# Adjacency-masked cosine attention with linear projection, residual and layer normalization

A Trainium2 kernel in raw Bass, and a series of changes to it. Each change is traced through the code, then its result is given.

The kernel splits 4096 rows into eight blocks of 512 and uses the symmetry of the cosine matrix: one unit computes the exponentials of block pair (I, J), and a tensor-engine transpose supplies (J, I). Four far units and the first near group are unrolled, a loop of six trips runs the middle near groups, and the last group is unrolled again with the output stage mixed in. Sync loads adjacency tiles into a ring of seven `raw` slots; vector transposes and masks them with Pool's help, scalar evaluates tanh and exp and copies blocks of `v` into `vJ` and `vI`, and the tensor engine forms cosines in fp16 halves and aggregates into `accD` and `accX`. The projected features `v` carry a column of ones, so the row sums come out of the same aggregation in `acc`. Ordering between engines is by explicit semaphores, and most of their counts in a unit are computed from its `g`, `pairs`, `group`, `turn` and `vI`.

## The reference

~~~python
import numpy as np
import jax
import jax.numpy as jnp
def _softmax(x, axis=-1):
    return jax.nn.softmax(x, axis=axis)
def _gelu(x):
    return jax.nn.gelu(x, approximate=True)
def _silu(x):
    return jax.nn.silu(x)
def _sigmoid(x):
    return jax.nn.sigmoid(x)
def _layernorm(x, axis=-1, eps=1e-05):
    m = jnp.mean(x, axis=axis, keepdims=True)
    v = jnp.var(x, axis=axis, keepdims=True)
    return (x - m) / jnp.sqrt(v + eps)
def _scatter_add(tgt, idx, src, axis=0):
    return tgt.at[idx].add(src)
def _segment_sum(src, seg, n):
    return jax.ops.segment_sum(src, seg, n)
kernel_name = 'mk_adj_resnorm_d1_adj_r2_68ea5c'
def setup_inputs(seed: int=0):
    np.random.seed(seed)
    _w = jnp.asarray
    def _rec_inputs():
        import jax
        import jax.numpy as jnp
        _gk = jax.random.key(seed)
        x = -0.0005207 + 1.001 * jax.random.normal(jax.random.fold_in(_gk, 1), (4096, 128), jnp.float32)
        _a = jax.random.bernoulli(jax.random.fold_in(_gk, 2), 0.000976562, (4096, 4096))
        _a = jnp.logical_or(_a, jnp.eye(4096, dtype=bool))
        _af = _a.astype(jnp.float32)
        adj = _af
        return (x, adj)
    x, adj = _rec_inputs()
    def _L0_gnn_setup():
        import jax, jax.numpy as jnp
        import numpy as np
        N = 4096
        D_IN = 128
        D_OUT = 128
        key = jax.random.key(seed)
        k_x, k_a, k_w, k_bias = jax.random.split(key, 4)
        x = jax.random.normal(k_x, (N, D_IN), dtype=jnp.float32)
        A_shape = jax.random.randint(k_a, (N, N), 0, 2).astype(jnp.float32)
        A_shape = A_shape.at[jnp.arange(N), jnp.arange(N)].set(1.0)
        lim = 1.0 / np.sqrt(D_IN)
        W = jax.random.uniform(k_w, (D_OUT, D_IN), jnp.float32, -lim, lim)
        bias = jax.random.uniform(k_bias, (D_OUT,), jnp.float32, -lim, lim)
        b = jnp.ones((1,), dtype=jnp.float32)
        return {'x': x, 'A_shape': A_shape, 'W': W, 'bias': bias, 'b': b}
    _L0_gnn_all = _L0_gnn_setup()
    _L0_gnn_in = {k: v for k, v in _L0_gnn_all.items() if k in ('W', 'bias', 'b')}
    del _L0_gnn_all
    return {'x': x, 'adj': adj, 'L0_gnn_W': _L0_gnn_in['W'], 'L0_gnn_bias': _L0_gnn_in['bias'], 'L0_gnn_b': _L0_gnn_in['b']}
def reference(x, adj, L0_gnn_W, L0_gnn_bias, L0_gnn_b):
    import jax
    import jax.numpy as jnp
    def _L0_gnn_ref(x, A_shape, W, bias, b):
        import jax, jax.numpy as jnp
        import numpy as np
        N = 4096
        D_IN = 128
        D_OUT = 128
        y = jnp.linalg.norm(x, axis=-1, keepdims=True)
        A = x @ x.T / (y @ y.T)
        A = A * b
        A = jnp.tanh(A / 8.0) * 8.0
        A = jnp.exp(A) * A_shape
        A = A / jnp.sum(A, axis=-1, keepdims=True)
        x = A @ x
        return x @ W.T + bias
    x = _layernorm(x + _L0_gnn_ref(x, adj, L0_gnn_W, L0_gnn_bias, L0_gnn_b), axis=-1)
    return x
_drawn_inputs = setup_inputs
def setup_inputs(seed=0):
    import zlib
    import numpy as np
    out = dict(_drawn_inputs(seed))
    spreads = {}
    factors = {}
    for name, (base, spread) in spreads.items():
        noise = np.random.default_rng([zlib.crc32(name.encode()), seed]).standard_normal(out[name].shape)
        drawn = base * np.exp(spread * noise) if base else spread * noise
        out[name] = jnp.asarray(drawn.astype(out[name].dtype))
    for name, factor in factors.items():
        out[name] = (out[name] * factor).astype(out[name].dtype)
    return out
~~~

## The kernel

This version passes the check below.

~~~python
import concourse.bass as bass
from concourse import mybir
from contextlib import ExitStack
def adj_attention_layernorm(nc, x, adj, w, bias, b, out):
    fp32 = mybir.dt.float32
    fp16 = mybir.dt.float16
    ALU = mybir.AluOpType
    ACT = mybir.ActivationFunctionType
    AX = mybir.AxisListType
    N, D = x.shape
    P = 128
    Q = 32
    B = 512
    NB = N // B
    C = B // P
    NC = N // P
    F = D - 1
    SPLIT = 2.0 ** 12
    EPS = 1e-5
    WARM = 28
    NEAR = 3
    UNITS = 1 + NEAR
    FAR = NB // 2
    ABLK = 1 + 2 * NEAR
    RING = ABLK
    LOAD = 16 * (P // Q)
    ctx = ExitStack()
    with ctx:
        def sb(name, shape, dt=fp32):
            return ctx.enter_context(nc.sbuf_tensor(name, shape, dt))
        def pb(name, shape, dt=fp32):
            return ctx.enter_context(nc.psum_tensor(name, shape, dt))
        def sem(name):
            return ctx.enter_context(nc.semaphore(name))
        xrow = sb("xrow", [P, NC, D])
        xs = sb("xs", [P, NC, D])
        xhi = sb("xhi", [P, NC, P], fp16)
        xlo = sb("xlo", [P, NC, P], fp16)
        v = sb("v", [P, NC, D])
        acc = sb("acc", [P, N])
        raw = [sb(f"raw{s}", [P, B // Q, P]) for s in range(RING)]
        dT = [sb(f"dT{s}", [P, C, B]) for s in range(2)]
        xT = [sb(f"xT{s}", [P, C, B]) for s in range(2)]
        E = [sb(f"E{s}", [P, C, B]) for s in range(2)]
        vJ = [sb(f"vJ{s}", [P, C, D]) for s in range(2)]
        vI = sb("vI", [P, C, D])
        xsT = [sb(f"xsT{s}", [P, B]) for s in range(2)]
        ident = sb("ident", [P, P])
        restore = sb("restore", [P, D + 1])
        wrow = sb("wrow", [P, P])
        wcT = sb("wcT", [P, P])
        wsum = sb("wsum", [P, 1])
        wmean = sb("wmean", [P, 1])
        bcol = sb("bcol", [P, 1])
        scale = sb("scale", [P, 1])
        biasb = sb("biasb", [P, D])
        ssq = sb("ssq", [P, NC])
        root = sb("root", [P, NC])
        nrm = sb("nrm", [P, NC])
        quo = sb("quo", [P, NC])
        rn = sb("rn", [P, NC])
        vn = sb("vn", [P, NC])
        rs = sb("rs", [P, NC])
        var = sb("var", [P, NC])
        std = sb("std", [P, NC])
        rstd = sb("rstd", [P, NC])
        xmean = sb("xmean", [P, NC])
        epsc = sb("epsc", [P, 1])
        warm = sb("warm", [P, 3])
        y = xs
        squares = [t[:, :, :].rearrange("p c n -> p (c n)").rearrange("p (j c n) -> p j c n", c=C, n=D)
                   for t in (dT[0], dT[1])]
        junk = sb("junk", [P, C, D])
        S = pb("S", [P, C, B])
        ET = [pb(f"ET{s}", [P, B]) for s in range(2)]
        accD = pb("accD", [P, B])
        accX = pb("accX", [P, B])
        s_x = [sem(f"s_x{k}") for k in range(N // B // 2)]
        s_raw = [sem(f"s_raw{s}") for s in range(RING)]
        s_vJ = [sem(f"s_vJ{s}") for s in range(2)]
        s_out = sem("s_out")
        s_w = sem("s_w")
        s_b = sem("s_b")
        s_bias = sem("s_bias")
        s_const = sem("s_const")
        s_id = sem("s_id")
        s_sq = sem("s_sq")
        s_ssq = sem("s_ssq")
        s_root = sem("s_root")
        s_eps = sem("s_eps")
        s_warm = sem("s_warm")
        s_nrm = sem("s_nrm")
        s_xs = sem("s_xs")
        s_wT = sem("s_wT")
        s_wc = sem("s_wc")
        s_xT = sem("s_xT")
        s_hi = sem("s_hi")
        s_cpT = sem("s_cpT")
        s_loV = sem("s_loV")
        s_loP = sem("s_loP")
        s_z = sem("s_z")
        s_v = sem("s_v")
        s_S = sem("s_S")
        s_tanh = sem("s_tanh")
        s_E = sem("s_E")
        s_tr = sem("s_tr")
        s_ET = sem("s_ET")
        s_dmV = sem("s_dmV")
        s_dmP = sem("s_dmP")
        s_xm = sem("s_xm")
        s_dagg = sem("s_dagg")
        s_xagg = sem("s_xagg")
        s_addD = sem("s_addD")
        s_addX = sem("s_addX")
        s_vI = sem("s_vI")
        s_scale = sem("s_scale")
        s_xb = sem("s_xb")
        s_xmean = sem("s_xmean")
        s_xc = sem("s_xc")
        s_fT = sem("s_fT")
        s_rs = sem("s_rs")
        s_y = sem("s_y")
        s_ssy = sem("s_ssy")
        s_std = sem("s_std")
        s_rstd = sem("s_rstd")
        s_o = sem("s_o")
        s_o_end = sem("s_o_end")
        block = ctx.enter_context(nc.Block())
        def block_of(J):
            return slice(C * J, C * J + C)
        def bc(t, J, n):
            return t[:, block_of(J)].unsqueeze(2).to_broadcast([P, C, n])
        def pairs_of(t, first, last):
            return t[:, :].rearrange("p (h j c) -> p h j c", h=2, c=C)[:, :, first:last, :]
        ring_uses = [0] * RING
        far_raw = []
        for k in range(2 * FAR):
            ring_uses[(k - 1) % RING] += 1
            far_raw.append(((k - 1) % RING, LOAD * ring_uses[(k - 1) % RING], k))
        def far_unit(k):
            return dict(g=k, I=k, J=k + FAR, pair=True, pairs=k + 1, group=k, opens=True, closes=True, slot=k % 2, turn=k // 2,
                        raw=far_raw[2 * k:2 * k + 2], new_I=True, vI=k + 1, early=k < 2)
        def near_unit(I, u, J=None):
            first = 2 * u - 1 if u else 0
            return dict(g=FAR + UNITS * I + u, I=I, J=J if J is not None else (I + u) & (NB - 1) if u else I, pair=u > 0,
                        pairs=FAR + NEAR * I + u, group=FAR + I, opens=u == 0, closes=u == NEAR, slot=u % 2,
                        turn=FAR // 2 + UNITS // 2 * I + u // 2,
                        raw=[(s, (I + ring_uses[s] + 1) * LOAD, 2 * FAR + ABLK * I + s)
                             for s in range(first, first + (2 if u else 1))],
                        new_I=u == 1, vI=FAR + I + 1, early=False)
        straight = [far_unit(k) for k in range(FAR)] + [near_unit(0, u) for u in range(UNITS)]
        last = [near_unit(NB - 1, u) for u in range(UNITS)]
        def place_of(t):
            return t["g"] if isinstance(t["g"], int) and t["g"] < FAR + UNITS else None
        def last_place_of(t):
            return t["g"] - last[0]["g"] if isinstance(t["g"], int) and t["g"] >= last[0]["g"] else None
        FINAL = [NEAR + u for u in range(UNITS)] + [0, 1, NB - 1, 2]
        EARLY = UNITS
        early_chunks = slice(C * FINAL[0], C * FINAL[EARLY - 1] + C)
        def final_of(n):
            half = 1 if n < EARLY else n % 2
            return S[:, 2 * half:2 * half + 2, 0:2 * (D + 2)].rearrange("p a (c n) -> p a c n", c=2)
        x_pairs = xrow[:, :, :].rearrange("p (h j c) d -> p h j c d", h=2, c=C)
        def projection_of(k, h):
            return S[:, 2 + h, :] if k else ET[h][:, :]
        def pair_squares(k):
            return squares[k // 2][:, 2 * (k % 2):2 * (k % 2) + 2]
        def run(engine, step):
            for k, t in enumerate(straight):
                step(t, straight[k - 1] if k >= 1 else None, straight[k - 2] if k >= 2 else None)
            J_regs = [engine.alloc_register(f"J{u}") for u in range(1, UNITS)]
            with engine.Fori(1, NB - 1) as I:
                J = [I]
                for u in range(1, UNITS):
                    engine.reg_alu(J_regs[u - 1], I, u, ALU.add)
                    engine.reg_alu(J_regs[u - 1], J_regs[u - 1], NB - 1, ALU.bitwise_and)
                    J.append(engine.snap(J_regs[u - 1], min_val=0, max_val=NB - 1))
                line = [near_unit(I - 1, UNITS - 2), near_unit(I - 1, UNITS - 1)] + \
                       [near_unit(I, u, J[u]) for u in range(UNITS)]
                for k in range(2, len(line)):
                    step(line[k], line[k - 1], line[k - 2])
            line = [near_unit(NB - 2, UNITS - 2), near_unit(NB - 2, UNITS - 1)] + last
            for k in range(2, len(line)):
                step(line[k], line[k - 1], line[k - 2])
        @block.sync
        def _(sp):
            def load_x(k):
                for J in (k, k + FAR):
                    for q in range(P // Q):
                        src = x[J * B + P * q:J * B + P * q + P, :].rearrange("(c r) d -> r c d", r=Q)
                        sp.dma_start(xrow[Q * q:Q * q + Q, block_of(J), :], src).then_inc(s_x[k], 16)
            sp.dma_start(wrow[:, :], w[:, :]).then_inc(s_w, 16)
            load_x(0)
            load_x(1)
            sp.dma_start(bcol[:, :], b.rearrange("(o n) -> o n", o=1).to_broadcast([P, 1])).then_inc(s_b, 16)
            def load(place, rows, cols):
                slot, _, before = place
                if not isinstance(before, int) or before >= RING:
                    sp.wait_ge(s_tr, before - RING + 1)
                for q in range(P // Q):
                    src = adj[bass.ds(rows * B, B), bass.ds(cols * B + P * q, P)]
                    sp.dma_start(raw[slot][Q * q:Q * q + Q, :, :], src.rearrange("(i r) n -> r i n", r=Q)) \
                        .then_inc(s_raw[slot], 16)
            def step(t, p1, p2):
                if place_of(t) in (FAR - 1, FAR, FAR + 1):
                    sp.wait_ge(s_vI, 16 * (place_of(t) - 1))
                load(t["raw"][0], t["I"], t["J"])
                if t["pair"]:
                    load(t["raw"][1], t["J"], t["I"])
                if place_of(t) == 0:
                    sp.dma_start(biasb[:, :], bias.rearrange("(o n) -> o n", o=1).to_broadcast([P, D])) \
                        .then_inc(s_bias, 16)
                    for k in range(2, FAR):
                        load_x(k)
            run(sp, step)
            for n, J in enumerate(FINAL):
                if n < NB - 1:
                    sp.wait_ge(s_o, n + 1)
                else:
                    sp.wait_ge(s_o_end, 1)
                for q in range(P // Q):
                    dst = out[J * B + P * q:J * B + P * q + P, :].rearrange("(c r) d -> r c d", r=Q)
                    sp.dma_start(dst, y[Q * q:Q * q + Q, block_of(J), :]).then_inc(s_out, 16)
            sp.wait_ge(s_out, LOAD * NB)
        @block.gpsimd
        def _(pool):
            nc.gpsimd.memset(ident[:, :], 0.0).then_inc(s_id, 1)
            nc.gpsimd.memset(restore[:, :], 0.0).then_inc(s_id, 1)
            pool.wait_ge(s_id, 2)
            nc.gpsimd.affine_select(out=ident[:, :], in_=ident[:, :], compare_op=ALU.not_equal, fill=1.0, base=0,
                                    pattern=[[-1, P]], channel_multiplier=1).then_inc(s_id, 1)
            nc.gpsimd.affine_select(out=restore[:, 0:F], in_=restore[:, 0:F], compare_op=ALU.not_equal, fill=1.0,
                                    base=0, pattern=[[-1, F]], channel_multiplier=1).then_inc(s_id, 1)
            nc.gpsimd.memset(restore[:, F:D], -1.0).then_inc(s_id, 1)
            pool.wait_ge(s_id, 5)
            nc.gpsimd.affine_select(out=restore[:, F:D], in_=restore[:, F:D], compare_op=ALU.not_equal, fill=0.0,
                                    base=-F, pattern=[[0, 1]], channel_multiplier=1).then_inc(s_id, 1)
            nc.gpsimd.affine_select(out=restore[:, D:D + 1], in_=restore[:, D:D + 1], compare_op=ALU.not_equal,
                                    fill=1.0, base=-F, pattern=[[0, 1]], channel_multiplier=1).then_inc(s_id, 1)
            nc.gpsimd.memset(v[:, :, F:D], 1.0).then_inc(s_const, 1)
            nc.gpsimd.memset(acc[:, :], 0.0).then_inc(s_const, 1)
            def lower_part(k):
                pool.wait_ge(s_cpT, 2 * k + 2)
                rows = block_of(k + FAR)
                nc.gpsimd.tensor_tensor(xlo[:, rows, :].rearrange("p c n -> p (c n)"), xsT[1][:, :],
                                        xhi[:, rows, :].rearrange("p c n -> p (c n)"), ALU.subtract) \
                    .then_inc(s_loP, 1)
            def scaled(k):
                pool.wait_ge(s_nrm, 5 * min(k, 2) + 5)
                for J in (k, k + FAR):
                    nc.gpsimd.tensor_tensor(xs[:, block_of(J), :], xrow[:, block_of(J), :], bc(rn, J, D), ALU.mult) \
                        .then_inc(s_xs, 1)
            scaled(1)
            def step(t, p1, p2):
                if place_of(t) is not None and 1 <= place_of(t) < FAR - 1:
                    scaled(place_of(t) + 1)
                pool.wait_ge(s_tr, t["raw"][0][2] + 1)
                pool.wait_ge(s_E, t["g"] * 2 + 2)
                for c in range(C // 2, C):
                    nc.gpsimd.tensor_tensor(dT[t["slot"]][:, c, :], E[t["slot"]][:, c, :], dT[t["slot"]][:, c, :],
                                            ALU.mult).then_inc(s_dmP, 1)
                k = place_of(t)
                if k is not None and k < FAR:
                    if k + 1 < FAR:
                        lower_part(k + 1)
                    pool.wait_ge(s_xs, 2 * k + 2)
                    if k == 0:
                        pool.wait_ge(s_bias, 16)
                    for J in (k, k + FAR):
                        part = xrow[:, block_of(J), :]
                        nc.gpsimd.tensor_tensor(part, part, biasb[:, :].unsqueeze(1).to_broadcast([P, C, D]),
                                                ALU.add).then_inc(s_xb, 1)
                elif k is not None:
                    for n, J in enumerate((k - FAR, k)):
                        pool.wait_ge(s_xmean, 2 * (k - FAR) + n + 1)
                        part = xrow[:, block_of(J), :]
                        nc.gpsimd.tensor_tensor(part, part, bc(xmean, J, D), ALU.subtract).then_inc(s_xc, 1)
            run(pool, step)
            for n, J in enumerate(FINAL[:-1]):
                pool.wait_ge(s_rstd, 1 if n < EARLY else n - EARLY + 2)
                nc.gpsimd.tensor_tensor(y[:, block_of(J), :], y[:, block_of(J), :], bc(rstd, J, D), ALU.mult) \
                    .then_inc(s_o, 1)
        @block.scalar
        def _(act):
            act.wait_ge(s_eps, 1)
            def table_of(func, n):
                nc.scalar.activation(warm[:, n:n + 1], epsc[:, :], func).then_inc(s_warm, 1)
            table_of(ACT.Sqrt, 0)
            def squared(k):
                act.wait_ge(s_x[k], 2 * LOAD)
                nc.scalar.activation(pair_squares(k), x_pairs[:, :, k], ACT.Square).then_inc(s_sq, 1)
            def rooted(first, last):
                act.wait_ge(s_ssq, last)
                nc.scalar.activation(pairs_of(root, first, last), pairs_of(ssq, first, last), ACT.Sqrt) \
                    .then_inc(s_root, 1)
            squared(0)
            rooted(0, 1)
            squared(1)
            def operands(k):
                for h in range(2):
                    act.wait_ge(s_xT, 2 * k + h + 1)
                    nc.scalar.activation(xhi[:, block_of(k + FAR * h), :].rearrange("p c n -> p (c n)"),
                                         S[:, h, :], ACT.Copy).then_inc(s_hi, 1)
                    if k >= 1 and h == 0:
                        act.wait_ge(s_z, 2 * k)
                        act.wait_ge(s_loV, k + 1)
                        if k >= 2:
                            act.wait_ge(s_loP, k - 1)
                    nc.scalar.activation(xsT[h][:, :], S[:, h, :], ACT.Copy).then_inc(s_cpT, 1)
            operands(0)
            rooted(1, 2)
            act.wait_ge(s_b, 16)
            nc.scalar.activation(scale[:, :], bcol[:, :], ACT.Copy, scale=1.0 / (8.0 * SPLIT * SPLIT)) \
                .then_inc(s_scale, 1)
            table_of(ACT.Tanh, 1)
            act.wait_ge(s_scale, 1)
            act.wait_ge(s_const, 2)
            def copy_v(dst, blk, s_done):
                act.dma_start(dst[:, :, :], v[:, bass.ds(blk * C, C), :]).then_inc(s_done, 16)
            def step(t, p1, p2):
                if p1 is not None and p1["new_I"]:
                    if not isinstance(p1["pairs"], int) or p1["pairs"] > 1:
                        act.wait_ge(s_xagg, p1["pairs"] - 1)
                    copy_v(vI, p1["I"], s_vI)
                k = place_of(t)
                if k is not None and k < FAR:
                    act.wait_ge(s_v, 2 * k + 2)
                if not t["early"]:
                    act.wait_ge(s_dagg, p2["g"] + 1)
                copy_v(vJ[t["slot"]], t["J"], s_vJ[t["slot"]])
                for h in range(2):
                    half = S[:, 2 * h:2 * h + 2, :]
                    act.wait_ge(s_S, t["g"] * 2 + (h + 1))
                    nc.scalar.activation(half, half, ACT.Tanh, scale=scale[:, :]).then_inc(s_tanh, 1)
                    if h == 0 and not t["early"]:
                        act.wait_ge(s_dmV, p2["g"] * 2 + 2)
                        act.wait_ge(s_dmP, p2["g"] * 2 + 2)
                        act.wait_ge(s_ET, p2["pairs"] * C)
                    act.wait_ge(s_tanh, t["g"] * 2 + (h + 1))
                    nc.scalar.activation(E[t["slot"]][:, 2 * h:2 * h + 2, :], half, ACT.Exp, scale=8.0) \
                        .then_inc(s_E, 1)
                if k == 0:
                    squared(2)
                    squared(3)
                if k is not None and k + 1 < FAR:
                    operands(k + 1)
                if k == 0:
                    rooted(2, FAR)
                    table_of(ACT.Tanh, 2)
                if k is not None and k >= FAR:
                    for n, J in enumerate((k - FAR, k)):
                        before = 2 * (k - FAR) + n
                        act.wait_ge(s_xb, before + 1)
                        if before >= 1:
                            act.wait_ge(s_xmean, before)
                        for m in range(C * J, C * J + C):
                            done = nc.scalar.activation(junk[:, m % C, :], xrow[:, m, :], ACT.Copy, scale=1.0 / D,
                                                        accum_out=xmean[:, m:m + 1])
                        done.then_inc(s_xmean, 1)
                if last_place_of(t) is not None:
                    variance(last_place_of(t))
            def variance(n):
                if n == 0:
                    act.wait_ge(s_xmean, NB)
                else:
                    act.wait_ge(s_ssy, n)
                act.wait_ge(s_y, n + 1)
                for m in range(C * FINAL[n], C * FINAL[n] + C):
                    done = nc.scalar.activation(junk[:, m % C, :], y[:, m, :], ACT.Square, accum_out=var[:, m:m + 1])
                done.then_inc(s_ssy, 1)
            def deviation(n, chunks):
                act.wait_ge(s_ssy, n + 1)
                nc.scalar.activation(std[:, chunks], var[:, chunks], ACT.Sqrt, scale=1.0 / D, bias=epsc[:, :]) \
                    .then_inc(s_std, 1)
            run(act, step)
            deviation(EARLY - 1, early_chunks)
            for n in range(EARLY, NB):
                variance(n)
                deviation(n, block_of(FINAL[n]))
        @block.vector
        def _(dve):
            def summed(k):
                dve.wait_ge(s_sq, k + 1)
                nc.vector.tensor_reduce(pairs_of(ssq, k, k + 1)[:, :, 0], pair_squares(k), axis=AX.X, op=ALU.add) \
                    .then_inc(s_ssq, 1)
            def norms(first, last):
                part = lambda t: pairs_of(t, first, last)
                n = 5 * first
                dve.wait_ge(s_root, first + 1)
                nc.vector.reciprocal(part(quo), part(root)).then_inc(s_nrm, 1)
                dve.wait_ge(s_nrm, n + 1)
                nc.vector.tensor_tensor(part(quo), part(quo), part(ssq), ALU.mult).then_inc(s_nrm, 1)
                dve.wait_ge(s_nrm, n + 2)
                nc.vector.tensor_tensor(part(quo), part(quo), part(root), ALU.add).then_inc(s_nrm, 1)
                dve.wait_ge(s_nrm, n + 3)
                nc.vector.tensor_scalar(part(vn), part(quo), 0.5 / SPLIT, None, ALU.mult).then_inc(s_nrm, 1)
                dve.wait_ge(s_nrm, n + 4)
                nc.vector.reciprocal(part(rn), part(vn)).then_inc(s_nrm, 1)
            def lower_part(k, h=0):
                dve.wait_ge(s_cpT, 2 * k + h + 1)
                rows = block_of(k + FAR * h)
                nc.vector.tensor_tensor(xlo[:, rows, :].rearrange("p c n -> p (c n)"), xsT[h][:, :],
                                        xhi[:, rows, :].rearrange("p c n -> p (c n)"), ALU.subtract) \
                    .then_inc(s_loV, 1)
            def projected(k):
                for h in range(2):
                    J = k + FAR * h
                    dve.wait_ge(s_z, 2 * k + h + 1)
                    nc.vector.tensor_tensor(v[:, block_of(J), 0:F],
                                            projection_of(k, h).rearrange("p (c n) -> p c n", n=D)[:, :, 0:F],
                                            bc(vn, J, F), ALU.mult).then_inc(s_v, 1)
            nc.vector.memset(epsc[:, :], EPS).then_inc(s_eps, 1)
            dve.wait_ge(s_wT, 1)
            nc.vector.tensor_reduce(wsum[:, :], accD[:, 0:P], axis=AX.X, op=ALU.add).then_inc(s_wc, 1)
            dve.wait_ge(s_wc, 1)
            nc.vector.tensor_scalar(wmean[:, :], wsum[:, :], 1.0 / D, None, ALU.mult).then_inc(s_wc, 1)
            dve.wait_ge(s_wc, 2)
            nc.vector.tensor_scalar(wcT[:, :], accD[:, 0:P], wmean[:, 0:1], None, ALU.subtract).then_inc(s_wc, 1)
            summed(0)
            norms(0, 1)
            dve.wait_ge(s_nrm, 5)
            for J in (0, FAR):
                nc.vector.tensor_tensor(xs[:, block_of(J), :], xrow[:, block_of(J), :], bc(rn, J, D), ALU.mult) \
                    .then_inc(s_xs, 1)
            summed(1)
            lower_part(0)
            lower_part(0, 1)
            norms(1, 2)
            projected(0)
            dve.wait_ge(s_const, 2)
            def transposes(place, dst):
                slot, arrived, _ = place
                dve.wait_ge(s_raw[slot], arrived)
                nc.vector.transpose(dst[:, :, :].rearrange("p c (k q r) -> p c q k r", q=P // Q, r=Q),
                                    raw[slot][:, :, :].rearrange("p i (c r) -> p c i r", r=Q)).then_inc(s_tr, 1)
            def add(total, rows, done):
                part = acc[:, bass.ds(rows * B, B)]
                nc.vector.tensor_tensor(part, total[:, :], part, ALU.add).then_inc(done, 1)
            def add_d(p):
                dve.wait_ge(s_dagg, p["g"] + 1)
                dve.wait_ge(s_addX, p["pairs"] - 1)
                if not isinstance(p["group"], int) or p["group"] > 0:
                    dve.wait_ge(s_addD, p["group"])
                add(accD, p["I"], s_addD)
            def add_x(p):
                dve.wait_ge(s_xagg, p["pairs"])
                if not isinstance(p["pairs"], int) or p["pairs"] > 1:
                    dve.wait_ge(s_addX, p["pairs"] - 1)
                    dve.wait_ge(s_addD, p["group"])
                add(accX, p["J"], s_addX)
            def adds(p):
                if p["closes"]:
                    add_d(p)
                if p["pair"]:
                    add_x(p)
            def residual(n):
                J = FINAL[n]
                sums = final_of(n)[:, :, :, D]
                if n == 0:
                    dve.wait_ge(s_xc, NB)
                dve.wait_ge(s_fT, n + 1)
                nc.vector.reciprocal(rs[:, block_of(J)].rearrange("p (a c) -> p a c", a=2), sums).then_inc(s_rs, 1)
                dve.wait_ge(s_rs, n + 1)
                for c in range(C):
                    m = C * J + c
                    done = nc.vector.scalar_tensor_tensor(y[:, m, :], final_of(n)[:, c // 2, c % 2, 0:D],
                                                          rs[:, m:m + 1], xrow[:, m, :], ALU.mult, ALU.add)
                done.then_inc(s_y, 1)
            def reciprocal_of_std(count, chunks):
                dve.wait_ge(s_std, count)
                nc.vector.reciprocal(rstd[:, chunks], std[:, chunks]).then_inc(s_rstd, 1)
            def step(t, p1, p2):
                s = t["slot"]
                if place_of(t) == 1:
                    norms(2, FAR)
                if place_of(t) in (0, 1):
                    dve.wait_ge(s_ssq, 2 * t["g"] + 2)
                if not t["early"]:
                    dve.wait_ge(s_dagg, p2["g"] + 1)
                transposes(t["raw"][0], dT[s])
                if p2 is not None:
                    adds(p2)
                if t["pair"]:
                    if not t["early"]:
                        dve.wait_ge(s_xagg, p2["pairs"])
                    transposes(t["raw"][1], xT[s])
                dve.wait_ge(s_E, t["g"] * 2 + 1)
                dve.wait_ge(s_tr, t["raw"][-1][2] + 1)
                for c in range(C // 2):
                    nc.vector.tensor_tensor(dT[s][:, c, :], E[s][:, c, :], dT[s][:, c, :], ALU.mult) \
                        .then_inc(s_dmV, 1)
                k = place_of(t)
                n = last_place_of(t)
                if n == 0:
                    residual(n)
                if t["pair"]:
                    for c in range(C):
                        if c == 2 and k == 0:
                            summed(2)
                        if c == 2 and k is not None and k + 1 < FAR:
                            lower_part(k + 1)
                        if c == 2 and k == 0:
                            summed(3)
                        if c == 2 and k is not None and k + 1 < FAR:
                            projected(k + 1)
                        if c == 2 and n is not None:
                            residual(n)
                        dve.wait_ge(s_ET, (t["pairs"] - 1) * C + (c + 1))
                        nc.vector.tensor_tensor(xT[s][:, c, :], ET[c % 2][:, :], xT[s][:, c, :], ALU.mult) \
                            .then_inc(s_xm, 1)
            run(dve, step)
            adds(last[-2])
            reciprocal_of_std(1, early_chunks)
            residual(EARLY)
            residual(EARLY + 1)
            reciprocal_of_std(2, block_of(FINAL[EARLY]))
            add_d(last[-1])
            residual(EARLY + 2)
            reciprocal_of_std(3, block_of(FINAL[EARLY + 1]))
            add_x(last[-1])
            reciprocal_of_std(4, block_of(FINAL[EARLY + 2]))
            residual(EARLY + 3)
            end = block_of(FINAL[-1])
            reciprocal_of_std(5, end)
            dve.wait_ge(s_rstd, 5)
            nc.vector.tensor_tensor(y[:, end, :], y[:, end, :], bc(rstd, FINAL[-1], D), ALU.mult).then_inc(s_o_end, 1)
        @block.tensor
        def _(pe):
            pe.wait_ge(s_id, 7)
            pe.wait_ge(s_w, 16)
            nc.tensor.transpose(accD[:, 0:P], wrow[:, :], ident[:, :]).then_inc(s_wT, 1)
            for n in range(WARM):
                nc.tensor.matmul(accX[:, 0:P], ident[:, :], ident[:, :], start=n == 0, stop=n == WARM - 1)
            def transpose_x(k):
                if k >= 1:
                    pe.wait_ge(s_E, 2 * k)
                for h in range(2):
                    pe.wait_ge(s_xs, 2 * k + h + 1)
                    for c in range(C):
                        done = nc.tensor.transpose(S[:, h, P * c:P * c + P], xs[:, C * (k + FAR * h) + c, :],
                                                   ident[:, :])
                    done.then_inc(s_xT, 1)
            def project(k):
                if k == 0:
                    pe.wait_ge(s_wc, 3)
                for h in range(2):
                    pe.wait_ge(s_cpT, 2 * k + h + 1)
                    for c in range(C):
                        done = nc.tensor.matmul(projection_of(k, h)[:, P * c:P * c + P], xsT[h][:, P * c:P * c + P],
                                                wcT[:, :], start=True, stop=True)
                    done.then_inc(s_z, 1)
            transpose_x(0)
            project(0)
            def moving(part, blk):
                return part[:, bass.ds(blk * C, C), :].rearrange("p c n -> p (c n)")
            def cosines(t):
                k = place_of(t)
                if k is not None and k < FAR:
                    pe.wait_ge(s_cpT, 2 * k + 2)
                    pe.wait_ge(s_loV, k + 2)
                    if k >= 1:
                        pe.wait_ge(s_loP, k)
                for c in range(C):
                    if k is not None and 1 <= k < FAR and c == 2:
                        pe.wait_ge(s_v, 2 * k + 2)
                    if last_place_of(t) is not None and last_place_of(t) >= 1 and c == 2:
                        pe.wait_ge(s_y, last_place_of(t))
                    if not (isinstance(t["g"], int) and t["g"] == 0) and c % 2 == 0:
                        pe.wait_ge(s_E, t["g"] * 2 - 1 + c // 2)
                    for n, (left, right) in enumerate(((xhi, xhi), (xhi, xlo), (xlo, xhi))):
                        done = nc.tensor.matmul(S[:, c, :], left[:, t["J"] * C + c, :], moving(right, t["I"]),
                                                start=n == 0, stop=n == 2)
                    if c % 2:
                        done.then_inc(s_S, 1)
            def aggregate_d(p):
                pe.wait_ge(s_vJ[p["slot"]], (p["turn"] + 1) * 16)
                if p["opens"] and not (isinstance(p["group"], int) and p["group"] == 0):
                    pe.wait_ge(s_addD, p["group"])
                for c in range(C):
                    if c == 0:
                        pe.wait_ge(s_dmV, p["g"] * 2 + 2)
                    if c == C // 2:
                        pe.wait_ge(s_dmP, p["g"] * 2 + 2)
                    done = nc.tensor.matmul(accD[:, :], vJ[p["slot"]][:, c, :], dT[p["slot"]][:, c, :],
                                            start=p["opens"] and c == 0, stop=p["closes"] and c == C - 1)
                done.then_inc(s_dagg, 1)
            def aggregate_x(p, h):
                if h == 0:
                    pe.wait_ge(s_vI, p["vI"] * 16)
                    if not isinstance(p["pairs"], int) or p["pairs"] > 1:
                        pe.wait_ge(s_addX, p["pairs"] - 1)
                    pe.wait_ge(s_xm, p["pairs"] * C)
                for c in range(2 * h, 2 * h + 2):
                    done = nc.tensor.matmul(accX[:, :], vI[:, c, :], xT[p["slot"]][:, c, :],
                                            start=c == 0, stop=c == C - 1)
                if h == 1:
                    done.then_inc(s_xagg, 1)
            def transpose_E(t, h):
                pe.wait_ge(s_E, t["g"] * 2 + 2)
                if place_of(t) == 0:
                    pe.wait_ge(s_v, 2)
                for k in range(2 * h, 2 * h + 2):
                    if k < 2:
                        if isinstance(t["pairs"], int) and t["pairs"] == 1:
                            pass
                        else:
                            pe.wait_ge(s_xm, (t["pairs"] - 1) * C - (1 - k))
                    else:
                        pe.wait_ge(s_xm, (t["pairs"] - 1) * C + (k - 1))
                    for c in range(C):
                        done = nc.tensor.transpose(ET[k % 2][:, P * c:P * c + P],
                                                   E[t["slot"]][:, c, P * k:P * k + P], ident[:, :])
                    done.then_inc(s_ET, 1)
            def finish(n):
                J = FINAL[n]
                if n < EARLY:
                    pe.wait_ge(s_E, last[n]["g"] * 2 + 2)
                    pe.wait_ge(s_addX, FAR + NEAR * J)
                    pe.wait_ge(s_addD, FAR + J + 1)
                elif n < NB - 2:
                    pe.wait_ge(s_addX, last[n - EARLY + 1]["pairs"])
                elif n == NB - 2:
                    pe.wait_ge(s_addD, last[-1]["group"] + 1)
                else:
                    pe.wait_ge(s_addX, last[-1]["pairs"])
                if n >= EARLY + 1:
                    pe.wait_ge(s_y, max(n - 1, EARLY))
                for c in range(C):
                    m = C * J + c
                    done = nc.tensor.matmul(final_of(n)[:, c // 2, c % 2, 0:D + 1], acc[:, P * m:P * m + P],
                                            restore[:, :], start=True, stop=True)
                done.then_inc(s_fT, 1)
            def step(t, p1, p2):
                cosines(t)
                if p1 is not None:
                    aggregate_d(p1)
                k = place_of(t)
                more = k is not None and k + 1 < FAR
                n = last_place_of(t)
                for h in range(2):
                    if more and h == 1:
                        project(k + 1)
                    if n == 0 and h == 1:
                        finish(n)
                    if t["pair"]:
                        transpose_E(t, h)
                    if n is not None and n >= 1 and h == 0:
                        finish(n)
                    if more and h == 0:
                        transpose_x(k + 1)
                    if p1 is not None and p1["pair"]:
                        aggregate_x(p1, h)
            run(pe, step)
            aggregate_d(last[-1])
            finish(EARLY)
            finish(EARLY + 1)
            aggregate_x(last[-1], 0)
            finish(EARLY + 2)
            aggregate_x(last[-1], 1)
            finish(EARLY + 3)
def kernel(x, adj, L0_gnn_W, L0_gnn_bias, L0_gnn_b):
    import numpy as np
    import concourse.bacc as bacc
    from concourse.bass_utils import run_bass_kernel_spmd
    nc = bacc.Bacc("TRN2", target_bir_lowering=False, num_devices=1)
    arrays = dict(x=x, adj=adj, w=L0_gnn_W, bias=L0_gnn_bias, b=L0_gnn_b)
    arrays = {f"in_{k}": np.ascontiguousarray(a) for k, a in arrays.items()}
    ins = [nc.dram_tensor(k, a.shape, mybir.dt.from_np(a.dtype), kind="ExternalInput").ap() for k, a in arrays.items()]
    out = nc.dram_tensor("out", x.shape, mybir.dt.float32, kind="ExternalOutput").ap()
    adj_attention_layernorm(nc, *ins, out)
    return run_bass_kernel_spmd(nc, [arrays], core_ids=[0]).results[0]["out"]
~~~

## The check

Each version is built for the chip and then run in the instruction-level simulator with its race detector on. The run must end, and the outputs must be finite and agree with the reference within bounds. A version can fail by a data race (a PSUM bank conflict among them), a semaphore race, a deadlock, NaN or inf, wrong values, a read of memory that it has not written, or a refusal by the build. The simulator fills memory that was never written with NaN and refuses most reads of bytes that still belong to an earlier tile.

## Change 1, to the kernel above

~~~diff
--- before.py
+++ after.py
@@ -17,7 +17,6 @@
     F = D - 1
     SPLIT = 2.0 ** 12
     EPS = 1e-5
-    WARM = 28
     NEAR = 3
     UNITS = 1 + NEAR
     FAR = NB // 2
@@ -66,7 +65,7 @@
         rstd = sb("rstd", [P, NC])
         xmean = sb("xmean", [P, NC])
         epsc = sb("epsc", [P, 1])
-        warm = sb("warm", [P, 3])
+        warm = sb("warm", [P, 2])
         y = xs
         squares = [t[:, :, :].rearrange("p c n -> p (c n)").rearrange("p (j c n) -> p j c n", c=C, n=D)
                    for t in (dT[0], dT[1])]
@@ -202,8 +201,6 @@
                     sp.dma_start(raw[slot][Q * q:Q * q + Q, :, :], src.rearrange("(i r) n -> r i n", r=Q)) \
                         .then_inc(s_raw[slot], 16)
             def step(t, p1, p2):
-                if place_of(t) in (FAR - 1, FAR, FAR + 1):
-                    sp.wait_ge(s_vI, 16 * (place_of(t) - 1))
                 load(t["raw"][0], t["I"], t["J"])
                 if t["pair"]:
                     load(t["raw"][1], t["J"], t["I"])
@@ -312,7 +309,7 @@
             act.wait_ge(s_b, 16)
             nc.scalar.activation(scale[:, :], bcol[:, :], ACT.Copy, scale=1.0 / (8.0 * SPLIT * SPLIT)) \
                 .then_inc(s_scale, 1)
-            table_of(ACT.Tanh, 1)
+            nc.scalar.activation(warm[:, 1:2], epsc[:, :], ACT.Tanh).then_inc(s_warm, 1)
             act.wait_ge(s_scale, 1)
             act.wait_ge(s_const, 2)
             def copy_v(dst, blk, s_done):
@@ -339,14 +336,13 @@
                     act.wait_ge(s_tanh, t["g"] * 2 + (h + 1))
                     nc.scalar.activation(E[t["slot"]][:, 2 * h:2 * h + 2, :], half, ACT.Exp, scale=8.0) \
                         .then_inc(s_E, 1)
+                if k == 1:
+                    rooted(2, FAR)
+                if k is not None and k + 1 < FAR:
+                    operands(k + 1)
                 if k == 0:
                     squared(2)
                     squared(3)
-                if k is not None and k + 1 < FAR:
-                    operands(k + 1)
-                if k == 0:
-                    rooted(2, FAR)
-                    table_of(ACT.Tanh, 2)
                 if k is not None and k >= FAR:
                     for n, J in enumerate((k - FAR, k)):
                         before = 2 * (k - FAR) + n
@@ -396,6 +392,11 @@
                 nc.vector.tensor_scalar(part(vn), part(quo), 0.5 / SPLIT, None, ALU.mult).then_inc(s_nrm, 1)
                 dve.wait_ge(s_nrm, n + 4)
                 nc.vector.reciprocal(part(rn), part(vn)).then_inc(s_nrm, 1)
+                dve.wait_ge(s_nrm, n + 5)
+            def scaled(k):
+                for J in (k, k + FAR):
+                    nc.vector.tensor_tensor(xs[:, block_of(J), :], xrow[:, block_of(J), :], bc(rn, J, D), ALU.mult) \
+                        .then_inc(s_xs, 1)
             def lower_part(k, h=0):
                 dve.wait_ge(s_cpT, 2 * k + h + 1)
                 rows = block_of(k + FAR * h)
@@ -418,14 +419,12 @@
             nc.vector.tensor_scalar(wcT[:, :], accD[:, 0:P], wmean[:, 0:1], None, ALU.subtract).then_inc(s_wc, 1)
             summed(0)
             norms(0, 1)
-            dve.wait_ge(s_nrm, 5)
-            for J in (0, FAR):
-                nc.vector.tensor_tensor(xs[:, block_of(J), :], xrow[:, block_of(J), :], bc(rn, J, D), ALU.mult) \
-                    .then_inc(s_xs, 1)
+            scaled(0)
             summed(1)
             lower_part(0)
             lower_part(0, 1)
             norms(1, 2)
+            scaled(1)
             projected(0)
             dve.wait_ge(s_const, 2)
             def transposes(place, dst):
@@ -472,7 +471,8 @@
             def step(t, p1, p2):
                 s = t["slot"]
                 if place_of(t) == 1:
-                    norms(2, FAR)
+                    summed(2)
+                    summed(3)
                 if place_of(t) in (0, 1):
                     dve.wait_ge(s_ssq, 2 * t["g"] + 2)
                 if not t["early"]:
@@ -490,18 +490,17 @@
                     nc.vector.tensor_tensor(dT[s][:, c, :], E[s][:, c, :], dT[s][:, c, :], ALU.mult) \
                         .then_inc(s_dmV, 1)
                 k = place_of(t)
+                if k == 1:
+                    norms(2, FAR)
+                if k is not None and 1 <= k < FAR - 1:
+                    scaled(k + 1)
                 n = last_place_of(t)
                 if n == 0:
                     residual(n)
                 if t["pair"]:
                     for c in range(C):
-                        if c == 2 and k == 0:
-                            summed(2)
                         if c == 2 and k is not None and k + 1 < FAR:
                             lower_part(k + 1)
-                        if c == 2 and k == 0:
-                            summed(3)
-                        if c == 2 and k is not None and k + 1 < FAR:
                             projected(k + 1)
                         if c == 2 and n is not None:
                             residual(n)
@@ -529,8 +528,6 @@
             pe.wait_ge(s_id, 7)
             pe.wait_ge(s_w, 16)
             nc.tensor.transpose(accD[:, 0:P], wrow[:, :], ident[:, :]).then_inc(s_wT, 1)
-            for n in range(WARM):
-                nc.tensor.matmul(accX[:, 0:P], ident[:, :], ident[:, :], start=n == 0, stop=n == WARM - 1)
             def transpose_x(k):
                 if k >= 1:
                     pe.wait_ge(s_E, 2 * k)
~~~

The change adds `scaled` to the vector queue, moves later squares, sums and norms to other points in the first two units, and removes the warm-up matmuls and the sync queue's `s_vI` waits. Two things are to be checked: whether each block of `xs` has one writer that `s_xs` counts, and whether `summed(2)` and `summed(3)` read their squares before `transposes` overwrites `dT[1]`.

`transpose_x` waits for `s_xs` at `2 * k + h + 1`, which allows one increment per block. The vector queue now issues `scaled(1)` after `norms(1, 2)`, whose last wait is `s_nrm` 10, and writes `xs` blocks 1 and 5. Pool's own `scaled(1)`, which the diff leaves standing ahead of Pool's `step`, waits for the same `s_nrm` 10 and writes the same two blocks. One count releases both queues, and neither waits for the other's write. Block 1 of `xs` is written twice with no order, a data race. The doubled increments also let `s_xs` reach 4 before block 5 is written, but that is met later, at the tensor engine's read.

`squared(2)` and `squared(3)` fill `dT[1]`. In the vector's second unit `summed(2)` and `summed(3)` come first, after `s_sq` 3 and 4; then `dve.wait_ge(s_ssq, 2 * t["g"] + 2)` waits for 4, ahead of `transposes(t["raw"][0], dT[s])`. The squares are read before they are overwritten, so only the double writer of `xs` breaks the version.

Verdict: it fails with a data race.

Result: the version failed with a data race.

~~~text
RaceCondition: Single-core race (core 0)
WRITE(xs) without proper synchronization with prior op WRITE(xs) which is DVE instruction #21, but this WRITE is only synchronized with DVE instructions through #20.
Prior Instruction I-1188 : DVE TensorTensor wait:S[s_nrm]>=10 out=[dt.float32@xs_set+512:[[4096, 128], [1, 512]]] in=[dt.float32@xrow_set+512:[[4096, 128], [1, 512]], dt.float32@rn_set+4:[[32, 128], [1, 4], [0, 128]]] op=AluOpType.mult  update:S[s_xs]++1
Current Instruction I-473 :  PL TensorTensor wait:S[s_nrm]>=10 out=[dt.float32@xs_set+512:[[4096, 128], [1, 512]]] in=[dt.float32@xrow_set+512:[[4096, 128], [1, 512]], dt.float32@rn_set+4:[[32, 128], [1, 4], [0, 128]]] op=AluOpType.mult  update:S[s_xs]++1
~~~

## Change 2, to the kernel above

~~~diff
--- before.py
+++ after.py
@@ -202,8 +202,6 @@
                     sp.dma_start(raw[slot][Q * q:Q * q + Q, :, :], src.rearrange("(i r) n -> r i n", r=Q)) \
                         .then_inc(s_raw[slot], 16)
             def step(t, p1, p2):
-                if place_of(t) in (FAR - 1, FAR, FAR + 1):
-                    sp.wait_ge(s_vI, 16 * (place_of(t) - 1))
                 load(t["raw"][0], t["I"], t["J"])
                 if t["pair"]:
                     load(t["raw"][1], t["J"], t["I"])
~~~

The change removes the sync queue's waits on `s_vI` before the adjacency loads of three units around the end of the far units. Two things are to be checked: whether the `s_tr` wait in `load` alone keeps each `raw` slot from being overwritten before its transpose has read it, and whether the copies into `vI` and their readers are ordered without the sync queue.

`load` waits for `s_tr` at `before - RING + 1` once `before` is 7 or more. Load number n goes to slot (n - 1) mod 7, so it overwrites load n - 7, and the wait for n - 6 covers that load's transpose. The vector queue is a strict FIFO that transposes loads in number order, one increment each. The three units named in the removed lines issue loads 6 to 10. Load 6 is the first into slot 5; loads 7, 8, 9 and 10 wait for `s_tr` 1, 2, 3 and 4, the transposes of loads 0 to 3. Each slot has been read before it is refilled.

Scalar alone writes `vI`. After the first copy, each `copy_v(vI, p1["I"], s_vI)` follows a wait for `s_xagg` at `p1["pairs"] - 1`, so the old contents have been aggregated. `aggregate_x` waits for `s_vI` at `p["vI"] * 16`: 16 to 64 for the far units, 80 for near group 0, one copy each. Sync touches neither `v` nor `vI`; its waits for 32, 48 and 64 only delayed loads.

Verdict: it passes the check.

Result: the version passed the check.

## Change 3, on top of change 2

~~~diff
--- before.py
+++ after.py
@@ -144,10 +144,10 @@
             first = 2 * u - 1 if u else 0
             return dict(g=FAR + UNITS * I + u, I=I, J=J if J is not None else (I + u) & (NB - 1) if u else I, pair=u > 0,
                         pairs=FAR + NEAR * I + u, group=FAR + I, opens=u == 0, closes=u == NEAR, slot=u % 2,
-                        turn=FAR // 2 + UNITS // 2 * I + u // 2,
+                        turn=UNITS // 2 * (I - 1) + u // 2 + u % 2,
                         raw=[(s, (I + ring_uses[s] + 1) * LOAD, 2 * FAR + ABLK * I + s)
                              for s in range(first, first + (2 if u else 1))],
-                        new_I=u == 1, vI=FAR + I + 1, early=False)
+                        new_I=u == 1, vI=I + 1, early=False)
         straight = [far_unit(k) for k in range(FAR)] + [near_unit(0, u) for u in range(UNITS)]
         last = [near_unit(NB - 1, u) for u in range(UNITS)]
         def place_of(t):
@@ -570,8 +570,12 @@
                                                 start=n == 0, stop=n == 2)
                     if c % 2:
                         done.then_inc(s_S, 1)
+            def reads_v(p):
+                return place_of(p) is not None or last_place_of(p) is not None
             def aggregate_d(p):
-                pe.wait_ge(s_vJ[p["slot"]], (p["turn"] + 1) * 16)
+                direct = reads_v(p)
+                if not direct:
+                    pe.wait_ge(s_vJ[p["slot"]], (p["turn"] + 1) * 16)
                 if p["opens"] and not (isinstance(p["group"], int) and p["group"] == 0):
                     pe.wait_ge(s_addD, p["group"])
                 for c in range(C):
@@ -579,17 +583,21 @@
                         pe.wait_ge(s_dmV, p["g"] * 2 + 2)
                     if c == C // 2:
                         pe.wait_ge(s_dmP, p["g"] * 2 + 2)
-                    done = nc.tensor.matmul(accD[:, :], vJ[p["slot"]][:, c, :], dT[p["slot"]][:, c, :],
+                    v_of_J = v[:, C * p["J"] + c, :] if direct else vJ[p["slot"]][:, c, :]
+                    done = nc.tensor.matmul(accD[:, :], v_of_J, dT[p["slot"]][:, c, :],
                                             start=p["opens"] and c == 0, stop=p["closes"] and c == C - 1)
                 done.then_inc(s_dagg, 1)
             def aggregate_x(p, h):
+                direct = reads_v(p)
                 if h == 0:
-                    pe.wait_ge(s_vI, p["vI"] * 16)
+                    if not direct:
+                        pe.wait_ge(s_vI, p["vI"] * 16)
                     if not isinstance(p["pairs"], int) or p["pairs"] > 1:
                         pe.wait_ge(s_addX, p["pairs"] - 1)
                     pe.wait_ge(s_xm, p["pairs"] * C)
                 for c in range(2 * h, 2 * h + 2):
-                    done = nc.tensor.matmul(accX[:, :], vI[:, c, :], xT[p["slot"]][:, c, :],
+                    v_of_I = v[:, C * p["I"] + c, :] if direct else vI[:, c, :]
+                    done = nc.tensor.matmul(accX[:, :], v_of_I, xT[p["slot"]][:, c, :],
                                             start=c == 0, stop=c == C - 1)
                 if h == 1:
                     done.then_inc(s_xagg, 1)
@@ -597,6 +605,7 @@
                 pe.wait_ge(s_E, t["g"] * 2 + 2)
                 if place_of(t) == 0:
                     pe.wait_ge(s_v, 2)
+                    pe.wait_ge(s_const, 1)
                 for k in range(2 * h, 2 * h + 2):
                     if k < 2:
                         if isinstance(t["pairs"], int) and t["pairs"] == 1:
~~~

The tensor engine reads `v` directly in the straight-line and last units, `turn` and `vI` of the near units are renumbered, and a wait on `s_const` is added. Two things are to be checked: whether the direct reads of `v` follow its writes by the vector engine and by Pool, and whether the renumbered `s_vJ` and `s_vI` counts match the copies that the scalar queue issues.

The tensor queue waits for `s_v` 2 and `s_const` 1 in the first unit's `transpose_E`, and for `s_v` at `2 * k + 2` in the `cosines` of far units 1 to 3. Each aggregation that reads those blocks comes at least a unit later. Pool's memset of `v` is issued before that of `acc`, and each Pool core works in order, so the first `s_const` increment is for `v`. The direct reads follow both writers.

Scalar still issues every copy. With `g` 1 it copies block 0 into `vI`; with `g` 2 it waits for `s_xagg` 1 and copies block 1 there. In the version it starts from, `s_xagg` 1 implied that `aggregate_x` had awaited `s_vI` 16. Now `direct` skips that wait. The Trainium skill's page "DMA: Bandwidth & Descriptors" orders two DMAs of one queue only by the completion semaphore, so the two writes of `vI` race.

The counts are wrong too: unit (1, 0) awaits `s_vJ[0]` 16, though its copy is the fifth there, 80. That is met only later, in the loop.

Verdict: it fails with a data race.

Result: the version failed with a data race.

~~~text
RaceCondition: Single-core race (core 0)
WRITE(vI) without proper synchronization with prior op WRITE(vI) that updates s_vI to 16, but this WRITE only waited on s_vI >= 0. Both are SDMA packets (numbered per (queue, engine) ring, over the whole run, in the order their producers registered them): prior is packets on HWDGE queue of Activation (qActDynamicHW) engines 0,1,2,3,4,5,6,7,8,9,10,11,12,13,14,15 (#1 on engine 0); current is packets on HWDGE queue of Activation (qActDynamicHW) engines 0,1,2,3,4,5,6,7,8,9,10,11,12,13,14,15 (#3 on engine 0): same ring (engine 0), but no packet from #1 up to (not including) #3 carries DMB or WB, an [cut]
[cut]
~~~

## Change 4, to the kernel above

~~~diff
--- before.py
+++ after.py
@@ -314,7 +314,6 @@
                 .then_inc(s_scale, 1)
             table_of(ACT.Tanh, 1)
             act.wait_ge(s_scale, 1)
-            act.wait_ge(s_const, 2)
             def copy_v(dst, blk, s_done):
                 act.dma_start(dst[:, :, :], v[:, bass.ds(blk * C, C), :]).then_inc(s_done, 16)
             def step(t, p1, p2):
~~~

The change removes the scalar queue's wait for `s_const` to reach 2, which stood ahead of the first `copy_v`. Two things are to be checked: whether the first copies out of `v` are still ordered after Pool's memset of `v[:, :, F:D]`, and whether the zeroing of `acc` is still ordered before the vector engine's first `add`.

Pool writes ones into `v[:, :, F:D]` and then zeroes `acc`, and each memset adds one to `s_const`. Scalar's first copy is `copy_v(vJ[t["slot"]], t["J"], s_vJ[t["slot"]])` in unit 0, which reads all 128 columns of block 4, column 127 included. Ahead of it stands the wait for `s_v` at `2 * k + 2`, which is 2. Those increments come from `projected(0)` on the vector queue, which writes only columns `0:F`; that queue's `dve.wait_ge(s_const, 2)` stands after `projected(0)`. The tensor engine behind `s_xT` and `s_z` has waited on Pool only for `s_id` 7, and those seven instructions are issued before the two memsets. No chain that reaches the copy passes through `s_const`. The DMA can read column 127 before the ones are there, a data race on `v`.

After its memset `acc` is first touched by `add`, reached through `adds(p2)` in the vector's third unit. `dve.wait_ge(s_const, 2)` precedes `run(dve, step)`, so the zeroing comes first and this place holds. The copies out of `v` alone break the version.

Verdict: it fails with a data race.

Result: the version failed with a data race.

~~~text
RaceCondition: Single-core race (core 0)
READ(v) without proper synchronization with prior op WRITE(v) which is Pool instruction #13, but this READ is only synchronized with Pool instructions through #12. The current op is SDMA packets on HWDGE queue of Activation (qActDynamicHW) engines 0,1,2,3,4,5,6,7,8,9,10,11,12,13,14,15 (#0 on engine 0).
Prior Instruction I-473 :  PL Memset out=[dt.float32@v_set+127:[[4096, 128], [128, 32]]] mode=Const constant=1065353216  update:S[s_const]++1
Current Instruction I-675 : ACT DMACopy wait:S[s_v]>=2 out=[dt.float32@vJ0_set:[[512, 128], [1, 512]]] in=[dt.float32@v_set+2048:[[4096, 128], [1, 512]]] queue=qActDynamicHW mode=Copy oob_is_err=True cce_op=AluOpType.bypass single_packet=False ant_dge_precooked=False  update:S[s_vJ0]+=16
~~~

## Change 5, on top of change 2

~~~diff
--- before.py
+++ after.py
@@ -66,7 +66,7 @@
         rstd = sb("rstd", [P, NC])
         xmean = sb("xmean", [P, NC])
         epsc = sb("epsc", [P, 1])
-        warm = sb("warm", [P, 3])
+        warm = sb("warm", [P, 2])
         y = xs
         squares = [t[:, :, :].rearrange("p c n -> p (c n)").rearrange("p (j c n) -> p j c n", c=C, n=D)
                    for t in (dT[0], dT[1])]
@@ -243,15 +243,7 @@
                 nc.gpsimd.tensor_tensor(xlo[:, rows, :].rearrange("p c n -> p (c n)"), xsT[1][:, :],
                                         xhi[:, rows, :].rearrange("p c n -> p (c n)"), ALU.subtract) \
                     .then_inc(s_loP, 1)
-            def scaled(k):
-                pool.wait_ge(s_nrm, 5 * min(k, 2) + 5)
-                for J in (k, k + FAR):
-                    nc.gpsimd.tensor_tensor(xs[:, block_of(J), :], xrow[:, block_of(J), :], bc(rn, J, D), ALU.mult) \
-                        .then_inc(s_xs, 1)
-            scaled(1)
             def step(t, p1, p2):
-                if place_of(t) is not None and 1 <= place_of(t) < FAR - 1:
-                    scaled(place_of(t) + 1)
                 pool.wait_ge(s_tr, t["raw"][0][2] + 1)
                 pool.wait_ge(s_E, t["g"] * 2 + 2)
                 for c in range(C // 2, C):
@@ -281,9 +273,7 @@
         @block.scalar
         def _(act):
             act.wait_ge(s_eps, 1)
-            def table_of(func, n):
-                nc.scalar.activation(warm[:, n:n + 1], epsc[:, :], func).then_inc(s_warm, 1)
-            table_of(ACT.Sqrt, 0)
+            nc.scalar.activation(warm[:, 0:1], epsc[:, :], ACT.Sqrt).then_inc(s_warm, 1)
             def squared(k):
                 act.wait_ge(s_x[k], 2 * LOAD)
                 nc.scalar.activation(pair_squares(k), x_pairs[:, :, k], ACT.Square).then_inc(s_sq, 1)
@@ -310,7 +300,7 @@
             act.wait_ge(s_b, 16)
             nc.scalar.activation(scale[:, :], bcol[:, :], ACT.Copy, scale=1.0 / (8.0 * SPLIT * SPLIT)) \
                 .then_inc(s_scale, 1)
-            table_of(ACT.Tanh, 1)
+            nc.scalar.activation(warm[:, 1:2], epsc[:, :], ACT.Tanh).then_inc(s_warm, 1)
             act.wait_ge(s_scale, 1)
             act.wait_ge(s_const, 2)
             def copy_v(dst, blk, s_done):
@@ -337,14 +327,13 @@
                     act.wait_ge(s_tanh, t["g"] * 2 + (h + 1))
                     nc.scalar.activation(E[t["slot"]][:, 2 * h:2 * h + 2, :], half, ACT.Exp, scale=8.0) \
                         .then_inc(s_E, 1)
+                if k == 1:
+                    rooted(2, FAR)
+                if k is not None and k + 1 < FAR:
+                    operands(k + 1)
                 if k == 0:
                     squared(2)
                     squared(3)
-                if k is not None and k + 1 < FAR:
-                    operands(k + 1)
-                if k == 0:
-                    rooted(2, FAR)
-                    table_of(ACT.Tanh, 2)
                 if k is not None and k >= FAR:
                     for n, J in enumerate((k - FAR, k)):
                         before = 2 * (k - FAR) + n
@@ -394,6 +383,11 @@
                 nc.vector.tensor_scalar(part(vn), part(quo), 0.5 / SPLIT, None, ALU.mult).then_inc(s_nrm, 1)
                 dve.wait_ge(s_nrm, n + 4)
                 nc.vector.reciprocal(part(rn), part(vn)).then_inc(s_nrm, 1)
+                dve.wait_ge(s_nrm, n + 5)
+            def scaled(k):
+                for J in (k, k + FAR):
+                    nc.vector.tensor_tensor(xs[:, block_of(J), :], xrow[:, block_of(J), :], bc(rn, J, D), ALU.mult) \
+                        .then_inc(s_xs, 1)
             def lower_part(k, h=0):
                 dve.wait_ge(s_cpT, 2 * k + h + 1)
                 rows = block_of(k + FAR * h)
@@ -416,14 +410,12 @@
             nc.vector.tensor_scalar(wcT[:, :], accD[:, 0:P], wmean[:, 0:1], None, ALU.subtract).then_inc(s_wc, 1)
             summed(0)
             norms(0, 1)
-            dve.wait_ge(s_nrm, 5)
-            for J in (0, FAR):
-                nc.vector.tensor_tensor(xs[:, block_of(J), :], xrow[:, block_of(J), :], bc(rn, J, D), ALU.mult) \
-                    .then_inc(s_xs, 1)
+            scaled(0)
             summed(1)
             lower_part(0)
             lower_part(0, 1)
             norms(1, 2)
+            scaled(1)
             projected(0)
             dve.wait_ge(s_const, 2)
             def transposes(place, dst):
@@ -470,7 +462,8 @@
             def step(t, p1, p2):
                 s = t["slot"]
                 if place_of(t) == 1:
-                    norms(2, FAR)
+                    summed(2)
+                    summed(3)
                 if place_of(t) in (0, 1):
                     dve.wait_ge(s_ssq, 2 * t["g"] + 2)
                 if not t["early"]:
@@ -488,18 +481,17 @@
                     nc.vector.tensor_tensor(dT[s][:, c, :], E[s][:, c, :], dT[s][:, c, :], ALU.mult) \
                         .then_inc(s_dmV, 1)
                 k = place_of(t)
+                if k == 1:
+                    norms(2, FAR)
+                if k is not None and 1 <= k < FAR - 1:
+                    scaled(k + 1)
                 n = last_place_of(t)
                 if n == 0:
                     residual(n)
                 if t["pair"]:
                     for c in range(C):
-                        if c == 2 and k == 0:
-                            summed(2)
                         if c == 2 and k is not None and k + 1 < FAR:
                             lower_part(k + 1)
-                        if c == 2 and k == 0:
-                            summed(3)
-                        if c == 2 and k is not None and k + 1 < FAR:
                             projected(k + 1)
                         if c == 2 and n is not None:
                             residual(n)
@@ -527,8 +519,6 @@
             pe.wait_ge(s_id, 7)
             pe.wait_ge(s_w, 16)
             nc.tensor.transpose(accD[:, 0:P], wrow[:, :], ident[:, :]).then_inc(s_wT, 1)
-            for n in range(WARM):
-                nc.tensor.matmul(accX[:, 0:P], ident[:, :], ident[:, :], start=n == 0, stop=n == WARM - 1)
             def transpose_x(k):
                 if k >= 1:
                     pe.wait_ge(s_E, 2 * k)
~~~

The change moves `scaled` from Pool to the vector queue, reorders the later squares, sums, roots and norms within the first two units, and removes the warm-up matmuls and one table warm-up. Two things are to be checked: whether the new order of `summed`, `rooted`, `norms`, `scaled` and `operands` leaves no circular wait, and whether Pool's bias addition to `xrow` follows the reads of that block.

Vector issues `summed(0)`, `norms(0, 1)` and `scaled(0)`; `s_xs` 2 releases `transpose_x(0)`, then `operands(0)` and `rooted(1, 2)`, so `norms(1, 2)` and `scaled(1)` raise `s_xs` to 4 before unit 0. There `transpose_x(1)`, `operands(1)`, `project(1)` and `projected(1)` follow in that order, `lower_part(1)` waits for the copies of `operands(1)`, and scalar ends with `squared(2)` and `squared(3)`. In unit 1 `summed(2)` and `summed(3)` raise `s_ssq` to 4 before `transposes` overwrites `dT[1]`. Scalar issues `rooted(2, FAR)`, the third `s_root`, before `operands(2)`. `norms(2, FAR)` and `scaled(2)` precede vector's `s_ET` waits, so `s_xs` is 6 before `lower_part(2)` needs `s_cpT` 5. `scaled(3)` stands likewise in unit 2. Every wait points back to work already released; no circle forms.

Pool adds the bias to blocks `k` and `k + FAR` after `s_xs` reaches `2 * k + 2`. Vector is a strict FIFO and issues `scaled(0)` to `scaled(3)` in order, so that count covers both reads. The other reader of the unbiased rows, `squared(k)`, precedes `scaled(k)` through `s_sq`, `s_ssq`, `s_root` and `s_nrm`. The addition follows every read of the unbiased rows.

Verdict: it passes the check.

Result: the version passed the check.
